# A change to a kernel

A Trainium2 kernel in Tile for eight cores. Each change is traced through the code before it is run; then its result is given, and at the end why.

## The inputs

From the reference program:

~~~python
kernel_name = 'mk_prb_d2_jaxref_r8_b97779'
~~~

The reference program's inputs, by name, type and shape, before any split over the cores:

~~~text
L0_attn_x: bfloat16 [2, 1024, 256]
L0_attn_Wq: bfloat16 [256, 256]
L0_attn_Wk: bfloat16 [256, 256]
L0_attn_Wv: bfloat16 [256, 256]
L0_attn_Wp: bfloat16 [256, 256]
L0_attn_bp: bfloat16 [256]
L0_ffn_W_fc: bfloat16 [1024, 256]
L0_ffn_W_proj: bfloat16 [256, 1024]
L1_attn_wq_a: bfloat16 [192, 256]
L1_attn_q_a_ln_w: bfloat16 [192]
L1_attn_wq_b: bfloat16 [3072, 192]
L1_attn_wkv_a: bfloat16 [128, 256]
L1_attn_kv_a_ln_w: bfloat16 [64]
L1_attn_wkv_b: bfloat16 [4096, 64]
L1_attn_wo: bfloat16 [256, 2048]
L1_ffn_w1: bfloat16 [704, 256]
L1_ffn_w2: bfloat16 [704, 256]
L1_ffn_w3: bfloat16 [256, 704]
~~~

## The kernel

This version passes the check below.

~~~python
import numpy as np
import ml_dtypes
import concourse.bass as bass
from concourse import mybir, masks
CORES = ("core_a", "core_b", "hbm")
G = [list(range(8))]
L0_SHIFT = 50.0
L1_SHIFT = 0.0
SUM_LO, SUM_HI = 1e-31, 1e35
MASKED = -3e38
QK_SCALE = 192.0 ** -0.5
F32_EPS = 1.1920929e-07
def input_shard_spec():
    return {
        "L0_attn_x": (None, CORES, None),
        "L0_attn_Wp": (None, None),
        "L0_ffn_W_fc": (CORES, None),
        "L0_ffn_W_proj": (None, CORES),
        "L1_attn_wq_a": (CORES, None),
        "L1_attn_wkv_a": (CORES, None),
        "L1_attn_wq_b": (CORES, None),
        "L1_attn_wkv_b": (CORES, None),
        "L1_attn_wo": (None, CORES),
        "L1_ffn_w1": (CORES, None),
        "L1_ffn_w2": (CORES, None),
        "L1_ffn_w3": (CORES, None),
    }
def rope_tables():
    inv = 1.0 / 10000.0 ** (np.arange(0, 64, 2, dtype=np.float32) / 64)
    f = np.arange(1024, dtype=np.float32)[:, None] * inv[None, :]
    emb = np.concatenate([f, f], axis=-1)
    return np.cos(emb), np.sin(emb)
def core_table():
    cos, sin = rope_tables()
    tab = np.zeros((8, 128, 658), np.float32)
    ji = np.arange(128)
    for r in range(8):
        pos = 128 * (ji // 16) + 16 * r + ji % 16
        tab[r, :, 0:128] = np.tile(cos[pos].T, (2, 1))
        tab[r, :, 128:256] = np.tile(sin[pos].T, (2, 1))
        tab[r, :, 256:320] = cos[pos]
        s = sin[pos].copy()
        s[:, :32] *= -1.0
        tab[r, :, 320:384] = s
        key = np.arange(128)
        tab[r, :, 384:400] = ((16 * r + np.arange(16))[None, :] >= key[:, None])
        tab[r, :, 400] = 128 * (ji // 16) + 16 * r
        tab[r, :, 401] = ji % 16
        tab[r, :, 402:530] = (key[None, :] >= key[:, None])
        tab[r, :, 530:658] = np.eye(128)
    return tab.astype(ml_dtypes.bfloat16)
def perm_table():
    m = np.zeros((64, 128), np.float32)
    for d in range(32):
        m[2 * d, d] = 1.0
        m[2 * d + 1, 32 + d] = 1.0
        m[2 * d + 1, 64 + d] = -1.0
        m[2 * d, 96 + d] = 1.0
    return m.astype(ml_dtypes.bfloat16)
def kernel(tc, ins, outs):
    nc = tc.nc
    dt = mybir.dt.bfloat16
    f32 = mybir.dt.float32
    A = mybir.ActivationFunctionType
    ALU = mybir.AluOpType
    AX = mybir.AxisListType
    out = outs[0]
    V, S, P, T = nc.vector, nc.scalar, nc.gpsimd, nc.tensor
    tab_d = nc.inline_tensor(core_table(), name="core_tab")
    perm_d = nc.inline_tensor(perm_table(), name="perm_tab")
    iota_d = nc.inline_tensor(np.arange(1024, dtype=np.float32), name="iota_tab")
    row_d = nc.inline_tensor((np.arange(128)[:, None] + 128 * np.arange(8)[None, :]).astype(np.float32), name="row_tab")
    with tc.sbuf_pool(name="sb", bufs=1) as sb, tc.sbuf_pool(name="wk", bufs=2) as wk, \
            tc.sbuf_pool(name="pt", bufs=6) as pt, \
            tc.psum_pool(name="psS", bufs=2) as psS, tc.psum_pool(name="psA", bufs=2) as psA, \
            tc.psum_pool(name="psG", bufs=2) as psG, tc.manual_schedule():
        made = {}
        def tile(shape, name, dtype=dt):
            if name not in made:
                made[name] = sb.tile(shape, dtype, name=name)
            return made[name]
        def gps(shape, dtype=f32):
            return psG.tile(shape, dtype, name="g")
        def bcast(dst, src, pattern, kind="repeat", **kw):
            with tc.collective(replica_groups=G, shared_outs=[dst], sems=1) as cc:
                inc = cc.remote_dma_broadcast_einops(dst, src, remote_sem=cc.sems[0], **{kind: pattern}, **kw)
                cc.wait_inc(cc.sems[0], inc, acquire=[dst])
        def load(eng, shape, name, src):
            t = tile(shape, name)
            eng.dma_start(out=t[:], in_=src)
            return t
        wqkv = tile([128, 3, 2, 256], "wqkv")
        def load_w(eng, i, n):
            eng.dma_start(out=wqkv[:, i], in_=ins["L0_attn_" + n].rearrange("(c p) e -> p c e", p=128))
        wqb = ins["L1_attn_wq_b"].rearrange("(h d) r -> d h r", d=192)
        x_own = load(nc.sync, [128, 2, 256], "x_own", ins["L0_attn_x"].rearrange("b p e -> p b e"))
        ident = load(S, [128, 128], "ident", tab_d[0, :, 530:658])
        load_w(S, 0, "Wk")
        load_w(nc.sync, 1, "Wq")
        load_w(nc.sync, 2, "Wv")
        wfp = tile([128, 512], "wfp")
        nc.sync.dma_start(out=wfp[:, 0:256], in_=ins["L0_ffn_W_fc"][:, :])
        nc.sync.dma_start(out=wfp[:, 256:512].rearrange("p (c e) -> p c e", c=2), in_=ins["L0_ffn_W_proj"].rearrange("(c p) e -> p c e", p=128))
        wo = load(nc.sync, [128, 2, 256], "wo", ins["L1_attn_wo"].rearrange("(c p) e -> p c e", p=128))
        wkvb = load(nc.sync, [128, 2, 2, 64], "wkvb", ins["L1_attn_wkv_b"].rearrange("(h k d) c -> d h k c", h=2, d=128))
        wqbn = load(nc.sync, [128, 2, 192], "wqbn", wqb[0:128])
        wqbp = load(nc.sync, [64, 2, 192], "wqbp", wqb[128:192])
        perm = load(nc.sync, [64, 128], "perm", perm_d[:, :])
        qw = load(nc.sync, [96, 2], "qw", ins["L1_attn_q_a_ln_w"].rearrange("(c p) -> p c", p=96))
        wqkva = tile([40, 256], "wqkva")
        nc.sync.dma_start(out=wqkva[0:16], in_=ins["L1_attn_wkv_a"][:, :])
        nc.sync.dma_start(out=wqkva[16:40], in_=ins["L1_attn_wq_a"][:, :])
        tri = load(nc.sync, [128, 128], "tri", tab_d[0, :, 402:530])
        w12 = tile([88, 2, 256], "w12")
        nc.sync.dma_start(out=w12[:, 0], in_=ins["L1_ffn_w1"][:, :])
        nc.sync.dma_start(out=w12[:, 1], in_=ins["L1_ffn_w2"][:, :])
        w3 = load(nc.sync, [32, 704], "w3", ins["L1_ffn_w3"][:, :])
        wp = load(nc.sync, [128, 2, 256], "wp", ins["L0_attn_Wp"].rearrange("(c p) e -> p c e", p=128))
        bp = load(nc.sync, [128, 256], "bp", ins["L0_attn_bp"][:].partition_broadcast(128))
        kvw = load(nc.sync, [128, 64], "kvw", ins["L1_attn_kv_a_ln_w"][:].partition_broadcast(128))
        pid = nc.sync.partition_id()
        tab = load(nc.sync, [128, 402], "tab", tab_d[bass.ds(pid, 1), :, 0:402].rearrange("o p f -> (o p) f"))
        negh = tile([128, 4], "negh", f32)
        P.memset(negh[:], -0.5)
        hot = tile([128, 512], "hot")
        V.memset(hot[:], 0.0)
        ones = tile([128, 128], "ones")
        V.memset(ones[:], 1.0)
        heater = [psA.tile([128, 512], f32, name="acc")]
        quiet = []
        def heat(n, spare=None):
            for _ in range(0 if quiet else n):
                T.matmul(heater[0][:] if spare is None else spare[:, 0], hot[:, 0:128], hot[:], start=True, stop=True)
        heat(5)
        shift0 = tile([128, 1], "shift0", f32)
        V.memset(shift0[:], -L0_SHIFT)
        sh1 = tile([128, 1], "sh1", f32)
        V.memset(sh1[:], -L1_SHIFT)
        warm = tile([128, 1], "warm", f32)
        S.activation(warm[:], shift0[:], A.Exp)
        vtk = tile([128, 2, 16, 32], "vtk")
        Vt = tile([128, 8, 4, 32], "Vt")
        packD = tile([128, 1024], "packD")
        packC = tile([128, 192], "packC")
        def rsqrt(out_, in_):
            P.tensor_tensor(out_, in_, negh[0:in_.shape[0], 0:in_.shape[1]], ALU.pow)
        def ln_stats(x, nm):
            st = tile([128, 2, 6], nm + "st", f32)
            mv = tile([128, 2, 2], nm + "mv", f32)
            rs = tile([128, 2], nm + "rs", f32)
            for b in range(2):
                V.bn_stats(st[:, b], x[:, b])
            for b in range(2):
                V.bn_aggr(mv[:, b], st[:, b])
            V.tensor_scalar(rs[:], mv[:, :, 1], 1e-5, None, ALU.add)
            rsqrt(rs[:], rs[:])
            return mv, rs
        def ln_apply(x, y, mv, rs):
            for b in range(2):
                V.tensor_scalar(y[:, b], x[:, b], mv[:, b, 0:1], rs[:, b:b + 1], ALU.subtract, ALU.mult)
        def layernorm(x, y, nm):
            ln_apply(x, y, *ln_stats(x, nm))
        def transpose2(y, yT):
            ps = gps([128, 2, 256], dt)
            for kc in range(2):
                for b in range(2):
                    T.transpose(ps[:, kc, 128 * b:128 * b + 128], y[:, b, 128 * kc:128 * kc + 128], ident[:])
            V.tensor_copy(yT[:], ps[:])
        xm = tile([128, 2, 256], "xm")
        bcast(xm[:].rearrange("p b e -> p (b e)"), x_own[:].rearrange("p b e -> p (b e)"), "R (S i) f -> S (R i) f", "rearrange")
        wq = tile([128, 512], "wq")
        packA = tile([128, 512], "packA")
        allA = tile([128, 8, 512], "allA")
        gsum = tile([128, 4], "gsum", f32)
        gall = tile([128, 8, 4], "gall", f32)
        packB = tile([128, 80], "packB")
        allB = tile([128, 8, 2, 40], "allB")
        allD = tile([128, 8, 1024], "allD")
        allC1 = tile([128, 4, 8, 88], "allC1")
        allC2 = tile([128, 8, 6, 32], "allC2")
        wpT = tile([128, 2, 256], "wpT")
        woT = tile([128, 2, 256], "woT")
        xnm = tile([128, 2, 256], "xnm")
        xnmT = tile([128, 2, 256], "xnmT")
        h2 = tile([128, 8, 256], "h2")
        x1 = tile([128, 2, 256], "x1", f32)
        x1b = tile([128, 2, 256], "x1b", f32)
        def ternary(w, n, q, nm):
            sc = tile([128, n], nm + "sc", f32)
            scb = tile([128, n], nm + "scb")
            th = tile([128, 2, n], nm + "th")
            g = tile([128, 3, 64 * n], nm + "g")
            wv = w.rearrange("p (n k) -> p n k", k=64)
            b3 = [128, n, 64]
            gv = g[:].rearrange("p t (n k) -> p t n k", k=64)
            V.tensor_reduce(sc[:], wv, axis=AX.X, op=ALU.add, apply_absolute_value=True)
            V.tensor_scalar(scb[:], sc[:], 1.0 / 64, None, ALU.mult)
            V.tensor_scalar(scb[:], scb[:], 1e-8, None, ALU.max)
            V.tensor_scalar(th[:, 0], scb[:], 0.5, None, ALU.mult)
            V.tensor_scalar(th[:, 1], scb[:], -0.5, None, ALU.mult)
            V.tensor_tensor(gv[:, 0], wv, th[:, 0].unsqueeze(2).to_broadcast(b3), ALU.is_gt)
            V.tensor_tensor(gv[:, 1], wv, th[:, 1].unsqueeze(2).to_broadcast(b3), ALU.is_lt)
            V.tensor_tensor(gv[:, 2], gv[:, 0], gv[:, 1], ALU.subtract)
            V.tensor_tensor(q.rearrange("p (n k) -> p n k", k=64), gv[:, 2], scb[:].unsqueeze(2).to_broadcast(b3), ALU.mult)
        def transposed(dst, blocks, eng):
            ps = gps([128, 2, 256], dt)
            for kc in range(2):
                for o in range(2):
                    T.transpose(ps[:, kc, 128 * o:128 * o + 128], blocks(kc, o), ident[:])
            if eng is S:
                S.activation(dst, ps[:], A.Copy)
            else:
                V.tensor_copy(dst, ps[:])
        xT0 = tile([128, 2, 256], "xT0")
        transposed(xT0[:], lambda kc, o: x_own[:, o, 128 * kc:128 * kc + 128], V)
        mv0, rs0 = ln_stats(x_own, "ln0")
        heat(1)
        wT = tile([128, 2, 3, 256], "wT")
        def weightT(i):
            transposed(wT[:, :, i], lambda kc, o: wqkv[:, i, o, 128 * kc:128 * kc + 128], S)
        P.memset(vtk[:], 1.0)
        P.memset(packD[:, 256:1024], 0.0)
        P.memset(packC[:], 0.0)
        kvo = tile([128, 8, 2, 65], "kvo")
        P.memset(kvo[:, :, :, 64:65], 1.0)
        okc = tile([128, 2], "okc", f32)
        onecol = tile([128, 1], "onecol", f32)
        V.memset(onecol[:], 1.0)
        def count_safe(col, sums, tmp):
            V.tensor_scalar(tmp, sums, SUM_LO, None, ALU.is_ge)
            V.scalar_tensor_tensor(tmp, sums, SUM_HI, tmp, ALU.is_le, ALU.mult, accum_out=okc[:, col:col + 1])
        weightT(0)
        weightT(1)
        pkq = psS.tile([128, 2, 512], f32, name="S")
        pcs = psS.tile([128, 2, 512], f32, name="S")
        cs = tile([128, 3, 256], "cs")
        for kc in range(2):
            T.matmul(pcs[:, 0], ones[:], wT[:, kc, 0:2], start=(kc == 0), stop=(kc == 1))
        S.activation(cs[:, 0:2], pcs[:, 0].rearrange("p (k o) -> p k o", k=2), A.Copy)
        for b in range(2):
            for kc in range(2):
                T.matmul(pkq[:, b], xT0[:, kc, 128 * b:128 * b + 128], wT[:, kc, 0:2], start=(kc == 0), stop=(kc == 1))
        weightT(2)
        nmr = tile([128, 2], "nmr", f32)
        V.scalar_tensor_tensor(nmr[:], mv0[:, :, 0], -1.0, rs0[:], ALU.mult, ALU.mult)
        tb = tile([128, 2, 3, 256], "tb")
        kf = tile([128, 2, 16, 16], "kf", f32)
        ktk = tile([128, 2, 16, 32], "ktk")
        qtk = tile([128, 2, 16, 32], "qtk")
        def j16(ap):
            return ap.rearrange("p (j d) -> p j d", d=16)
        def centred(dst, src, b, i):
            V.scalar_tensor_tensor(dst, j16(src), rs0[:, b:b + 1], j16(tb[:, b, i]), ALU.mult, ALU.add)
        for b in range(2):
            V.tensor_scalar(tb[:, b, 0:2], cs[:, 0:2], nmr[:, b:b + 1], None, ALU.mult)
            centred(kf[:, b], pkq[:, b, 0:256], b, 0)
            S.activation(ktk[:, b, :, 0:16], kf[:, b], A.Copy)
            P.tensor_tensor(ktk[:, b, :, 16:32], kf[:, b], ktk[:, b, :, 0:16], ALU.subtract)
            centred(qtk[:, b, :, 0:16], pkq[:, b, 256:512], b, 1)
            S.activation(qtk[:, b, :, 16:32], qtk[:, b, :, 0:16], A.Copy)
        pv = psA.tile([128, 2, 256], f32, name="acc")
        pcv = gps([128, 256])
        for kc in range(2):
            T.matmul(pcv[:], ones[:], wT[:, kc, 2], start=(kc == 0), stop=(kc == 1))
        S.activation(cs[:, 2], pcv[:], A.Copy)
        for b in range(2):
            for kc in range(2):
                T.matmul(pv[:, b], xT0[:, kc, 128 * b:128 * b + 128], wT[:, kc, 2], start=(kc == 0), stop=(kc == 1))
        QT = tile([128, 1024], "QT")
        KT = tile([128, 1024], "KT")
        VT = tile([128, 1024], "VT")
        def heads(src, dst, j0, j1, copy, wide=False):
            ps = psS.tile([128, 2, 16, 64], dt, name="S")[:, 0] if wide else gps([128, 16, 64], dt)[:]
            for b in range(2):
                for j in range(j0, j1):
                    for hh in range(2):
                        h = 2 * b + hh
                        T.transpose(ps[32 * h:32 * h + 32, j - j0], src[64 * hh:64 * hh + 64, b, j, :],
                                    ident[64 * hh:64 * hh + 64, 64 * hh:64 * hh + 64])
            copy(dst[:].rearrange("p (t j) -> p j t", j=16)[:, j0:j1], ps[:, 0:j1 - j0])
        qwf = tile([96, 2], "qwf", f32)
        P.tensor_copy(qwf[:], qw[:])
        def prep_out():
            transposed(woT[:], lambda hd, oc: wo[:, oc, 128 * hd:128 * hd + 128], S)
            ps = gps([128, 2, 40], dt)
            for k in range(2):
                T.transpose(ps[:, k], wqkva[:, 128 * k:128 * k + 128], ident[0:40, 0:40])
            S.activation(packB[:], ps[:].rearrange("p k m -> p (k m)"), A.Copy)
        def prep_q(ck):
            ps = gps([96, 384])
            for hd in range(2):
                T.matmul(ps[:, 64 - 64 * hd:128 - 64 * hd], wqbn[:, hd, 96 * ck:96 * ck + 96], wkvb[:, hd, 0, :], start=True, stop=True)
            for hd in range(2):
                T.matmul(ps[:, 128:384].rearrange("p (k h c) -> p k h c", k=2, h=2)[:, :, hd, :],
                         wqbp[:, hd, 96 * ck:96 * ck + 96], perm[:].rearrange("p (k c) -> p k c", k=2), start=True, stop=True)
            S.activation(packD[0:96, 256 + 384 * ck:256 + 384 * ck + 384], ps[:], A.Copy, scale=qwf[:, ck:ck + 1])
        ln1 = ln_stats(xm, "ln1")
        prep_out()
        heads(qtk, QT, 0, 16, S.copy, True)
        heads(ktk, KT, 0, 8, V.tensor_copy, True)
        ln_apply(xm, xnm, *ln1)
        heads(ktk, KT, 8, 16, V.tensor_copy)
        for ck in range(2):
            prep_q(ck)
        transpose2(xnm, xnmT)
        def bg_vtk(b):
            V.tensor_scalar(tb[:, b, 2], cs[:, 2], nmr[:, b:b + 1], None, ALU.mult)
            centred(vtk[:, b, :, 0:16], pv[:, b], b, 2)
        def bg_VT():
            heads(vtk, VT, 0, 16, V.tensor_copy)
        def bg_Vt():
            for half in range(2):
                ps = gps([128, 4, 128], dt)
                for k in range(4):
                    T.transpose(ps[:, k], VT[:, 512 * half + 128 * k:512 * half + 128 * k + 128], ident[:])
                V.tensor_copy(Vt[:, 4 * half:4 * half + 4].rearrange("p k h d -> p k (h d)"), ps[:])
        def bg_packA():
            ps = gps([128, 4, 128], dt)
            for k in range(2):
                T.transpose(ps[:, k], wq[:, 128 * k:128 * k + 128], ident[:])
                T.transpose(ps[:, 2 + k], wq[:, 256 + 128 * k:384 + 128 * k], ident[:])
            V.tensor_copy(packA[:], ps[:].rearrange("p a b -> p (a b)"))
        def bg_wcomb():
            ps = gps([128, 256])
            for hd in range(2):
                T.matmul(ps[64 * hd:64 * hd + 64, :], wkvb[:, hd, 1, :], woT[:, hd, :], start=True, stop=True)
            S.activation(packD[:, 0:256], ps[:], A.Copy)
        gather = tc.collective(replica_groups=G, shared_outs=[allB[:], allA[:], allD[:], gall[:]], sems=4)
        cc = gather.__enter__()
        def share(k, dst, src):
            inc = cc.remote_dma_broadcast_einops(dst, src, remote_sem=cc.sems[k], repeat="R p f -> S p R f")
            cc.wait_inc(cc.sems[k], inc, acquire=[dst])
        w12q = tile([88, 2, 256], "w12q")
        w12g = tile([88, 2, 256], "w12g")
        w3q = tile([32, 704], "w3q")
        w3g = tile([32, 704], "w3g")
        packW = tile([128, 4, 88], "packW")
        gs1 = tile([128, 4], "gs1", f32)
        gth = tile([128, 2, 3], "gth", f32)
        ones32 = tile([128, 128], "ones32", f32)
        fr = tile([128, 2], "fr", f32)
        hold = {}
        def bg_gsum():
            V.memset(gsum[:], 0.0)
            V.memset(ones32[:], 1.0)
            V.tensor_reduce(gsum[0:88, 0:2], w12[:], axis=AX.X, op=ALU.add, apply_absolute_value=True)
            V.tensor_reduce(gsum[0:32, 2:3], w3[:], axis=AX.X, op=ALU.add, apply_absolute_value=True)
        def bg_share():
            share(2, allA[:], packA[:])
            share(0, allB[:].rearrange("p r k m -> p r (k m)"), packB[:])
            share(1, allD[:], packD[:])
        def bg_share2():
            share(3, gall[:], gsum[:])
            gather.__exit__(None, None, None)
        def bg_wpT():
            transposed(wpT[:], lambda kc, oc: wp[:, oc, 128 * kc:128 * kc + 128], V)
        def bg_gs1():
            V.tensor_reduce(gs1[:], gall[:].rearrange("p r k -> p k r"), axis=AX.X, op=ALU.add)
        def bg_gth():
            ps = gps([128, 4])
            T.matmul(ps[:], ones32[:], gs1[:], start=True, stop=True)
            V.tensor_scalar(gth[:, 0], ps[:, 0:3], 1.0 / (704 * 256), 1e-8, ALU.mult, ALU.add)
            V.tensor_scalar(gth[:, 1], gth[:, 0], -0.5, None, ALU.mult)
            V.tensor_scalar(gth[:, 0], gth[:, 0], 0.5, None, ALU.mult)
        def bg_w12():
            for i in range(2):
                V.tensor_scalar(w12g[:, i], w12[:, i], gth[0:88, 1, i:i + 1], None, ALU.is_lt)
                V.scalar_tensor_tensor(w12q[:, i], w12[:, i], gth[0:88, 0, i:i + 1], w12g[:, i], ALU.is_gt, ALU.subtract)
        def bg_w3():
            V.tensor_scalar(w3g[:], w3[:], gth[0:32, 1, 2:3], 0.5, ALU.is_lt, ALU.mult)
            V.tensor_scalar(w3q[:], w3[:], gth[0:32, 0, 2:3], 0.5, ALU.is_gt, ALU.mult)
            V.tensor_tensor(w3q[:], w3q[:], w3g[:], ALU.subtract)
        def bg_packW():
            ps = gps([128, 352], dt)
            for i in range(2):
                for kc in range(2):
                    T.transpose(ps[:, 176 * i + 88 * kc:176 * i + 88 * kc + 88], w12q[:, i, 128 * kc:128 * kc + 128], ident[0:88, 0:88])
            V.tensor_copy(packW[:].rearrange("p k m -> p (k m)"), ps[:])
        def bg_packC():
            ps = gps([128, 192], dt)
            for k in range(6):
                n = 128 if k < 5 else 64
                T.transpose(ps[0:n, 32 * k:32 * k + 32], w3q[:, 128 * k:128 * k + n], ident[0:32, 0:32])
            V.tensor_copy(packC[:, 0:160], ps[:, 0:160])
            V.tensor_copy(packC[0:64, 160:192], ps[0:64, 160:192])
        def bg_shareC():
            with tc.collective(replica_groups=G, shared_outs=[allC1[:], allC2[:]], sems=1) as cc:
                inc = 0
                for k in range(4):
                    inc += cc.remote_dma_broadcast_einops(allC1[:, k], packW[:, k], remote_sem=cc.sems[0], repeat="R p f -> S p R f")
                inc += cc.remote_dma_broadcast_einops(allC2[:].rearrange("p r k m -> p r (k m)"), packC[:], remote_sem=cc.sems[0], repeat="R p f -> S p R f")
                cc.wait_inc(cc.sems[0], inc, acquire=[allC1[:], allC2[:]])
        def bg_hid(r2):
            ps = gps([128, 2, 256])
            for u in range(2):
                r = 2 * r2 + u
                for kc in range(2):
                    T.matmul(ps[:, u], allA[:, r, 128 * kc:128 * kc + 128], xnmT[:, kc, :], start=(kc == 0), stop=(kc == 1))
            sl = slice(2 * r2, 2 * r2 + 2)
            hr = wk.tile([128, 2, 256], dt, name="hr")
            V.tensor_scalar(hr[:], ps[:], 0.0, None, ALU.max)
            V.tensor_tensor(h2[:, sl], hr[:], hr[:], ALU.mult)
        def bg_gram():
            ps = gps([128, 2, 128])
            for b in range(2):
                for r in range(8):
                    hb = h2[:, r, 128 * b:128 * b + 128]
                    T.matmul(ps[:, b], hb, hb, start=(r == 0), stop=(r == 7))
            gj = tile([128, 128], "gj", f32)
            for b in range(2):
                V.scalar_tensor_tensor(gj[:], ps[:, b], 1.0 / 1024, ident[:], ALU.mult, ALU.mult, accum_out=fr[:, b:b + 1])
            V.tensor_scalar(fr[:], fr[:], F32_EPS, None, ALU.add)
            rsqrt(fr[:], fr[:])
        def bg_proj(b):
            if b == 0:
                hold["proj"] = gps([128, 2, 256])
            ps = hold["proj"]
            for r in range(8):
                T.matmul(ps[:, b], h2[:, r, 128 * b:128 * b + 128], allA[:, r, 256:512], start=(r == 0), stop=(r == 7))
        xb = tile([128, 2, 256], "xb", f32)
        def bg_bias():
            P.tensor_tensor(xb[:], xm[:], bp[:].unsqueeze(1).to_broadcast([128, 2, 256]), ALU.add)
        def bg_x1():
            for b in range(2):
                V.scalar_tensor_tensor(x1b[:, b], hold["proj"][:, b], fr[:, b:b + 1], xb[:, b], ALU.mult, ALU.add)
        ctxS = tile([128, 8, 128], "ctxS")
        steps = [(c, kb) for c in range(2) for kb in range(4 * c + 4)]
        accs = {}
        ptiles = {}
        def scores0(s):
            c, kb = steps[s]
            o = max(0, 128 * kb - 512 * c)
            n = 512 - o
            p = pt.tile([128, 4, 512], dt, name="p")
            ptiles[s] = p
            for hp in range(2):
                st = psS.tile([128, 2, 512], f32, name="S")
                for u in range(2):
                    h = 2 * hp + u
                    T.matmul(st[:, u, 0:n], KT[32 * h:32 * h + 32, 128 * kb:128 * kb + 128],
                             QT[32 * h:32 * h + 32, 512 * c + o:512 * c + 512], start=True, stop=True)
                S.activation(p[:, 2 * hp:2 * hp + 2, 0:n], st[:, :, 0:n], A.Exp, bias=shift0[:], scale=0.25)
                if s == 11:
                    V.tensor_tensor(p[:, 2 * hp:2 * hp + 2, 0:128], p[:, 2 * hp:2 * hp + 2, 0:128],
                                    tri[:].unsqueeze(1).to_broadcast([128, 2, 128]), ALU.mult)
                elif kb >= 4 * c:
                    P.affine_select(p[:, 2 * hp:2 * hp + 2, 0:128], p[:, 2 * hp:2 * hp + 2, 0:128], pattern=[[0, 2], [1, 128]],
                                    compare_op=ALU.is_ge, fill=0.0, base=0, channel_multiplier=-1)
        def values0(s):
            c, kb = steps[s]
            o = max(0, 128 * kb - 512 * c)
            n = 512 - o
            if kb == 0:
                accs[c] = psA.tile([128, 512], f32, name="acc")
            acc = accs[c]
            p = ptiles.pop(s)
            for h in range(4):
                T.matmul(acc[32 * h:32 * h + 32, o:512], Vt[:, kb, h, :], p[:, h, 0:n],
                         start=(kb == 0), stop=(kb == 4 * c + 3))
            if kb == 4 * c + 3:
                (S.copy if c else V.tensor_copy)(ctxS[:, :, 64 * c:64 * c + 64].rearrange("p s (j i) -> p j s i", i=16),
                                                 acc[:].rearrange("p (j s i) -> p j s i", j=4, s=8))
        S_, V_ = scores0, values0
        S_(0)
        bg_wcomb()
        ternary(wfp[:], 8, wq[:], "t")
        S_(1)
        bg_vtk(0)
        bg_packA()
        bg_share()
        bg_vtk(1)
        S_(2)
        S_(3)
        bg_VT()
        S_(4)
        bg_Vt()
        S_(5)
        V_(0)
        V_(1)
        bg_hid(0)
        S_(6)
        V_(2)
        V_(3)
        bg_hid(1)
        S_(7)
        V_(4)
        bg_hid(2)
        V_(5)
        bg_gsum()
        bg_share2()
        S_(8)
        bg_hid(3)
        V_(6)
        S_(9)
        V_(7)
        bg_gram()
        S_(10)
        bg_proj(0)
        V_(8)
        S_(11)
        bg_proj(1)
        bg_gs1()
        bg_bias()
        V_(9)
        bg_wpT()
        V_(10)
        V_(11)
        bg_x1()
        heat(6)
        def exact_rows(lhsT, rhs, pos, scale, values):
            st = psS.tile([128, 2, 512], f32, name="S")
            for u in range(2):
                T.matmul(st[:, u], lhsT, rhs[u], start=True, stop=True)
            xs = pt.tile([128, 2, 512], f32, name="p")
            xpq = pt.tile([128, 2, 8, 128], dt, name="p")
            xp, xpT = xpq[:, 0], xpq[:, 1]
            mx = tile([128, 1], "mx", f32)
            V.tensor_scalar(xs[:], tile([128, 2, 512], "iota", f32)[:], pos, MASKED, ALU.is_gt, ALU.mult)
            V.tensor_tensor(xs[:], st[:], xs[:], ALU.add)
            V.tensor_reduce(mx[:], xs[:].rearrange("p u k -> p (u k)"), axis=AX.X, op=ALU.max)
            V.tensor_scalar(mx[:], mx[:], -scale, None, ALU.mult)
            S.activation(xp.rearrange("p j k -> p (j k)"), xs[:].rearrange("p u k -> p (u k)"), A.Exp, bias=mx[:], scale=scale)
            ps = gps([128, 8, 128], dt)
            for j in range(8):
                T.transpose(ps[:, j], xp[:, j], ident[:])
            V.tensor_copy(xpT, ps[:])
            ps = gps([128, values[0].shape[-1]])
            for j in range(8):
                T.matmul(ps[:], xpT[:, j], values[j], start=(j == 0), stop=(j == 7))
            return ps
        def exact0():
            nc.sync.dma_start(out=tile([128, 2, 512], "iota", f32)[:].rearrange("p u k -> p (u k)"), in_=iota_d[:].partition_broadcast(128))
            rows = load_f32(row_d)
            xo = tile([128, 4, 32], "xo")
            xr = tile([128, 1], "xr", f32)
            for qb in range(8):
                for h in range(4):
                    hs = slice(32 * h, 32 * h + 32)
                    ps = exact_rows(QT[hs, 128 * qb:128 * qb + 128], [KT[hs, 512 * u:512 * u + 512] for u in range(2)],
                                    rows[:, qb:qb + 1], 0.25, [Vt[:, j, h, :] for j in range(8)])
                    V.reciprocal(xr[:], ps[:, 16:17])
                    V.tensor_scalar(xo[:, h], ps[:], xr[:], None, ALU.mult)
                ps = gps([128, 128], dt)
                T.transpose(ps[:], xo[:].rearrange("p h d -> p (h d)"), ident[:])
                V.tensor_copy(ctxS[:, :, 16 * qb:16 * qb + 16], ps[:].rearrange("p (s i) -> p s i", i=16))
        def load_f32(src):
            t = tile([128, 8], "rows", f32)
            nc.sync.dma_start(out=t[:], in_=src[:, :])
            return t
        p1 = []
        def after_attention(exact):
            ctxR = tile([128, 8, 128], "ctxR")
            if not exact:
                heater[0] = psA.tile([128, 512], f32, name="acc")
            bcast(ctxR[:], ctxS[:], "R p S f -> S p R f", "rearrange")
            if not exact:
                bg_gth()
                bg_w12()
                bg_packW()
                bg_w3()
                bg_packC()
            if not exact:
                for k in range(4):
                    pp = pt.tile([128, 2, 8, 128], dt, name="p")
                    for u in range(2):
                        j = 2 * k + u
                        if j:
                            P.memset(pp[:, u, :, 0:16 * j], 0.0)
                        p1.append(pp[:, u])
            ctx = tile([128, 2, 8, 2, 16], "ctx")
            rc = tile([128, 8, 4], "rc", f32)
            ps = gps([128, 8, 4, 32], dt)
            for k in range(8):
                T.transpose(ps[:, k].rearrange("p h d -> p (h d)"), ctxR[:, k], ident[:])
            sums0 = ps[:, :, :, 16]
            V.reciprocal(rc[:], sums0)
            for b in range(2):
                V.tensor_tensor(ctx[:, b], ps[:, :, 2 * b:2 * b + 2, 0:16],
                                rc[:, :, 2 * b:2 * b + 2].unsqueeze(3).to_broadcast([128, 8, 2, 16]), ALU.mult)
            if not exact:
                count_safe(0, sums0, tile([128, 8, 4], "oks", f32)[:])
            heat(3)
            ctxT = tile([128, 2, 2, 128], "ctxT")
            for b in range(2):
                ps = gps([128, 2, 128], dt)
                for kc in range(2):
                    T.transpose(ps[:, kc], ctx[:, b, 4 * kc:4 * kc + 4].rearrange("p r h d -> p (r h d)"), ident[:])
                (V.tensor_copy if b == 0 else S.copy)(ctxT[:, b], ps[:])
            xc = tile([128, 2, 256], "xc")
            st1 = tile([128, 2, 6], "st1", f32)
            mv1 = tile([128, 2, 2], "mv1", f32)
            v1 = tile([128, 2], "v1", f32)
            rs1 = tile([128, 2], "rs1", f32)
            xcT = tile([128, 2, 256], "xcT")
            for b in range(2):
                ps = gps([128, 256])
                for kc in range(2):
                    T.matmul(ps[:], ctxT[:, b, kc], wpT[:, kc, :], start=(kc == 0), stop=(kc == 1))
                V.tensor_tensor(x1[:, b], ps[:], x1b[:, b], ALU.add)
                V.bn_stats(st1[:, b], x1[:, b])
                V.bn_aggr(mv1[:, b], st1[:, b])
                V.tensor_scalar(xc[:, b], x1[:, b], mv1[:, b, 0:1], None, ALU.subtract)
            heat(7)
            V.tensor_scalar(v1[:], mv1[:, :, 1], 1e-5, None, ALU.add)
            rsqrt(rs1[:], v1[:])
            ps = gps([128, 2, 256], dt)
            for b in range(2):
                for kc in range(2):
                    T.transpose(ps[:, kc, 128 * b:128 * b + 128], xc[:, b, 128 * kc:128 * kc + 128], ident[:])
            heat(2)
            V.tensor_copy(xcT[:], ps[:])
            lat = [psA.tile([128, 512], f32, name="acc"), gps([128, 512])]
            for lo, hi, o0 in ((0, 16, 0), (16, 40, 128)):
                for b in range(2):
                    for kc in range(2):
                        T.matmul(lat[b][:, o0:o0 + 8 * (hi - lo)], xcT[:, kc, 128 * b:128 * b + 128], allB[:, :, kc, lo:hi],
                                 start=(kc == 0), stop=(kc == 1))
            heat(8)
            ktok = tile([128, 2, 128], "ktok")
            qn = tile([128, 2, 192], "qn")
            ss = tile([128, 4], "ss", f32)
            rr = tile([128, 4], "rr", f32)
            junk = tile([128, 192], "junk")
            tr = tile([128, 2, 128], "tr")
            for b in range(2):
                V.tensor_scalar(tr[:, b], tab[:, 256:384], rs1[:, b:b + 1], None, ALU.mult)
            S.activation(junk[:, 0:64], lat[0][:, 0:64], A.Square, scale=0.125, accum_out=ss[:, 0:1])
            S.activation(junk[:], lat[0][:, 128:320], A.Square, scale=192.0 ** -0.5, accum_out=ss[:, 2:3])
            qst = tile([128, 2, 6], "qst", f32)
            qmv = tile([128, 2, 2], "qmv", f32)
            V.bn_stats(qst[:, 0], lat[1][:, 0:64])
            V.bn_stats(qst[:, 1], lat[1][:, 128:320])
            V.bn_aggr(qmv[:, 0], qst[:, 0])
            V.bn_aggr(qmv[:, 1], qst[:, 1])
            ssv = ss[:].rearrange("p (k b) -> p k b", k=2)[:, :, 1]
            V.tensor_tensor(ssv, qmv[:, :, 0], qmv[:, :, 0], ALU.mult)
            V.tensor_tensor(ssv, ssv, qmv[:, :, 1], ALU.add)
            V.scalar_tensor_tensor(rr[:].rearrange("p (k b) -> p k b", k=2), v1[:].unsqueeze(1).to_broadcast([128, 2, 2]), 1e-6,
                                   ss[:].rearrange("p (k b) -> p k b", k=2), ALU.mult, ALU.add)
            rsqrt(rr[:], rr[:])
            ka = tile([128, 2, 64], "ka")
            kb_ = tile([128, 2, 64], "kb_")
            for b in (1, 0):
                kp = lat[b][:, 64:128].rearrange("p (n t) -> p t n", t=2)
                V.tensor_tensor(ka[:, b].rearrange("p (t n) -> p t n", t=2), kp, tr[:, b, 0:64].rearrange("p (t n) -> p t n", t=2), ALU.mult)
                for t in range(2):
                    V.tensor_tensor(kb_[:, b, 32 * t:32 * t + 32], kp[:, 1 - t], tr[:, b, 64 + 32 * t:96 + 32 * t], ALU.mult)
            V.tensor_tensor(ktok[:, :, 0:64], ka[:], kb_[:], ALU.add)
            for b in (1, 0):
                V.scalar_tensor_tensor(ktok[:, b, 64:128], lat[b][:, 0:64], rr[:, b:b + 1], kvw[:], ALU.mult, ALU.mult)
            kTl = tile([128, 2, 128], "kTl")
            ps = gps([128, 2, 128], dt)
            for b in range(2):
                T.transpose(ps[:, b], ktok[:, b], ident[:])
            V.tensor_copy(kTl[:], ps[:])
            kvl = tile([128, 2, 64], "kvl")
            V.tensor_copy(kvl[:], ktok[:, :, 64:128])
            for b in range(2):
                S.activation(qn[:, b], lat[b][:, 128:320], A.Copy, scale=rr[:, 2 + b:3 + b])
            kTg = tile([128, 8, 2, 128], "kTg")
            kvg = tile([128, 8, 2, 64], "kvg")
            with tc.collective(replica_groups=G, shared_outs=[kTg[:], kvg[:]], sems=2) as cc:
                inc = cc.remote_dma_broadcast_einops(kTg[:].rearrange("p r b t -> p r (b t)"), kTl[:].rearrange("p b t -> p (b t)"),
                                                     remote_sem=cc.sems[0], repeat="R p f -> S p R f")
                cc.wait_inc(cc.sems[0], inc, acquire=[kTg[:]])
                inc = cc.remote_dma_broadcast_einops(kvg[:].rearrange("p j b c -> p j (b c)"), kvl[:].rearrange("p b c -> p (b c)"),
                                                     remote_sem=cc.sems[1], repeat="R (j i) f -> S (R i) j f", sizes={"i": 16})
                cc.wait_inc(cc.sems[1], inc, acquire=[kvg[:]])
            if not exact:
                bg_shareC()
            qlT = tile([96, 2, 256], "qlT")
            ps = gps([96, 2, 256], dt)
            for b in range(2):
                for ck in range(2):
                    T.transpose(ps[:, ck, 128 * b:128 * b + 128], qn[:, b, 96 * ck:96 * ck + 96], ident[:])
            V.tensor_copy(qlT[:, 0], ps[:, 0])
            S.activation(qlT[:, 1], ps[:, 1], A.Copy)
            heat(2)
            kTA = tile([128, 2, 8, 128], "kTA")
            kTB = tile([128, 2, 8, 128], "kTB")
            def key_blocks(b):
                src = kTg[:, :, b, :].rearrange("p r (j i) -> p j r i", i=16)
                S.copy(kTB[0:64, b].rearrange("p j (r i) -> p j r i", i=16), src[64:128])
                V.tensor_copy(kTA[:, b].rearrange("p j (r i) -> p j r i", i=16), src)
                V.tensor_copy(kTB[64:128, b], kTA[0:64, b])
                P.tensor_copy(kvo[:, :, b, 0:64], kvg[:, :, b, :])
            qT = tile([128, 2, 2, 8, 128], "qT")
            cossin = tab[:, 0:256].rearrange("p (k t) -> p k t", k=2).unsqueeze(2).to_broadcast([128, 2, 2, 128])
            wqv = allD[0:96, :, 256:1024].rearrange("p r (k m) -> p r k m", k=2)
            def queries(b, c, early=False):
                if early:
                    st = psS.tile([128, 2, 512], f32, name="S")
                    psp = st[:, 0].rearrange("p (k u t) -> p k u t", k=2, u=2)
                    psa = gps([128, 2, 128])[:]
                else:
                    psp = gps([128, 2, 2, 128])[:]
                    psa = gps([128, 2, 128])[:]
                Rs = slice(2 * c, 2 * c + 2)
                for k in range(3):
                    for u in range(2):
                        for ck in range(2):
                            T.matmul(psp[:, k, u] if k < 2 else psa[:, u], wqv[:, 2 * c + u, ck, (128 + 128 * k) % 384:(128 + 128 * k) % 384 + 128],
                                     qlT[:, ck, 128 * b:128 * b + 128], start=(ck == 0), stop=(ck == 1))
                if early:
                    yield
                c12 = wk.tile([128, 2, 2, 128], dt, name="c12")
                V.tensor_tensor(c12[:], psp, cossin, ALU.mult)
                S.activation(qT[0:64, 1, b, Rs, :], psa[0:64], A.Copy)
                S.activation(qT[64:128, 0, b, Rs, :], psa[64:128], A.Copy)
                V.tensor_tensor(qT[0:64, 0, b, Rs, :], c12[0:64, 0], c12[0:64, 1], ALU.add)
                V.tensor_tensor(qT[64:128, 1, b, Rs, :], c12[64:128, 0], c12[64:128, 1], ALU.add)
                yield
            hid = tile([128, 6, 256], "hid")
            def ffn_chunk(k):
                n = 128 if k < 5 else 64
                ps = gps([128, 2, 256])
                for i in range(2):
                    for kc in range(2):
                        T.matmul(ps[0:n, i], allC1[:, 2 * i + kc].rearrange("p r m -> p (r m)")[:, 128 * k:128 * k + n], xlT[:, kc, :],
                                 start=(kc == 0), stop=(kc == 1))
                th = wk.tile([128, 256], f32, name="th")
                S.activation(th[0:n], ps[0:n, 0], A.Tanh, scale=0.5)
                V.scalar_tensor_tensor(hid[0:n, k], th[0:n], 1.0, ps[0:n, 1], ALU.add, ALU.mult)
            def ffn_out(b):
                ps = gps([128, 256])
                for k in range(6):
                    n = 128 if k < 5 else 64
                    T.matmul(ps[:], hid[0:n, k, 128 * b:128 * b + 128], allC2[0:n, :, k, :], start=(k == 0), stop=(k == 5))
                add_out(b, ps)
            xT = tile([128, 8, 2, 128], "xT")
            sums1 = tile([128, 4, 2, 4], "sums1", f32)
            ob = tile([128, 2, 256], "ob")
            bad = tile([1, 1], "bad", f32)
            bads = tile([1, 8, 1], "bads", f32)
            anybad = tile([1, 1], "anybad", mybir.dt.int32)
            og = tile([128, 2, 8, 256], "og")
            of = out.rearrange("b (j p) e -> p j b e", p=128)
            parts = [0, 0]
            def add_out(b, ps):
                parts[b] += 1
                if parts[b] < 3:
                    V.tensor_tensor(x1[:, b], ps[:], x1[:, b], ALU.add)
                else:
                    V.tensor_tensor(ob[:, b], ps[:], x1[:, b], ALU.add)
                    with tc.collective(replica_groups=G, shared_outs=[og[:, b], bads[:]], sems=3) as cc:
                        if b == 1 and not exact:
                            inc = cc.remote_dma_broadcast_einops(bads[:], bad[:], remote_sem=cc.sems[2], repeat="R p f -> S p R f")
                            cc.wait_inc(cc.sems[2], inc, acquire=[bads[:]])
                        for k in range(2):
                            half = og[:, b, 4 * k:4 * k + 4]
                            inc = cc.remote_dma_broadcast_einops(half, ob[64 * k:64 * k + 64, b], remote_sem=cc.sems[k],
                                                                 repeat="R (j i) f -> S (R i) j f", sizes={"i": 16})
                            cc.wait_inc(cc.sems[k], inc, acquire=[half])
                    for k in range(2):
                        nc.sync.dma_start(out=of[:, 4 * k:4 * k + 4, b, :], in_=og[:, b, 4 * k:4 * k + 4])
            def attn_out(b, q4):
                ps = gps([128, 256])
                for R in range(4 * q4, 4 * q4 + 4):
                    T.matmul(ps[:], xT[:, R, b, :], allD[:, R, 0:256], start=(R == 4 * q4), stop=(R == 4 * q4 + 3))
                add_out(b, ps)
            def run(g):
                for _ in g:
                    pass
            first = [queries(0, c, True) for c in range(2)]
            for g in first:
                next(g)
            key_blocks(0)
            for g in first:
                run(g)
            xl = tile([128, 2, 256], "xl")
            xlT = tile([128, 2, 256], "xlT")
            def bg_xl():
                for b in range(2):
                    V.tensor_scalar(xl[:, b], xc[:, b], rs1[:, b:b + 1], None, ALU.mult)
            work = {
                2: [lambda: run(queries(0, 2)), bg_xl], 4: [lambda: run(queries(0, 3))], 5: [lambda: transpose2(xl, xlT)], 6: [lambda: ffn_chunk(0)],
                10: [lambda: run(queries(1, 0))], 12: [lambda: run(queries(1, 1))], 13: [lambda: key_blocks(1)], 14: [lambda: ffn_chunk(1)],
                15: [lambda: ffn_chunk(2)], 18: [lambda: run(queries(1, 2))], 20: [lambda: run(queries(1, 3))], 21: [lambda: ffn_chunk(3)],
                22: [lambda: ffn_chunk(4)], 23: [lambda: ffn_chunk(5)], 27: [lambda: ffn_out(0)], 28: [lambda: ffn_out(1)],
            }
            m16 = tab[:, 384:400].unsqueeze(1).to_broadcast([128, 8, 16])
            def normalise(b, q4, aa):
                last = b == 1 and q4 == 1
                rc1 = wk.tile([128, 2, 4], f32, name="rc1")
                xn = wk.tile([128, 4, 2, 64], dt, name="xn")
                for u in range(2):
                    V.reciprocal(rc1[:, u], aa[u][:, :, 64])
                    if last and u == 1:
                        for k in range(4):
                            S.activation(xn[:, k, u, :], aa[u][:, k, 0:64], A.Copy, scale=rc1[:, u, k:k + 1])
                    else:
                        V.tensor_tensor(xn[:, :, u, :], aa[u][:, :, 0:64], rc1[:, u].unsqueeze(2).to_broadcast([128, 4, 64]), ALU.mult)
                    V.tensor_copy(sums1[:, 2 * b + q4, u], aa[u][:, :, 64])
                if last:
                    count_safe(1, sums1[:], tile([128, 4, 2, 4], "okt", f32)[:])
                    okn = tile([128, 1], "okn", f32)
                    V.tensor_tensor(okn[:], okc[:, 0:1], okc[:, 1:2], ALU.add)
                    heat(4, psS.tile([128, 2, 512], f32, name="S"))
                yield
                if last:
                    pst = [gps([128, 2, 128], dt) for _ in range(2)]
                    for k in range(4):
                        T.transpose(pst[k // 2][:, k % 2], xn[:, k].rearrange("p u c -> p (u c)"), ident[:])
                    pn = psS.tile([128, 2, 512], f32, name="S")
                    T.matmul(pn[0:1, 0, 0:1], okn[:], onecol[:], start=True, stop=True)
                    V.tensor_copy(xT[:, 4 * q4:4 * q4 + 2, b, :], pst[0][:])
                    S.copy(xT[:, 4 * q4 + 2:4 * q4 + 4, b, :], pst[1][:])
                    V.tensor_scalar(bad[:], pn[0:1, 0, 0:1], 128.0 * 64 - 0.5, None, ALU.is_lt)
                    heat(2, psS.tile([128, 2, 512], f32, name="S"))
                else:
                    ps = gps([128, 4, 128], dt)
                    for k in range(4):
                        T.transpose(ps[:, k], xn[:, k].rearrange("p u c -> p (u c)"), ident[:])
                    V.tensor_copy(xT[:, 4 * q4:4 * q4 + 4, b, :], ps[:])
                yield
                attn_out(b, q4)
                yield
            steps1 = [(b, q4, j) for b in range(2) for q4 in range(2) for j in (0, 7, 1, 6, 2, 5, 3, 4)]
            acc1 = {}
            pend = []
            def scores1(s):
                b, q4, j = steps1[s]
                n = 128 - 16 * j
                st = psS.tile([128, 2, 512], f32, name="S")
                sv = st[:, :, 0:4 * n].rearrange("p u (h q) -> p u h q", q=n)
                for u, kk in enumerate((kTA, kTB)):
                    T.matmul(sv[:, u], kk[:, b, j, :], qT[:, u, b, 4 * q4:4 * q4 + 4, 16 * j:128], start=True, stop=True)
                p = p1[j]
                S.activation(p[:, :, 16 * j:128].rearrange("p (u h) q -> p u h q", u=2), sv, A.Exp, bias=sh1[:], scale=QK_SCALE)
                V.tensor_tensor(p[:, :, 16 * j:16 * j + 16], p[:, :, 16 * j:16 * j + 16], m16, ALU.mult)
            def values1(s):
                b, q4, j = steps1[s]
                if j == 0:
                    acc1[b, q4] = (psA.tile([128, 4, 65], f32, name="acc"), psA.tile([128, 4, 65], f32, name="acc"))
                aa = acc1[b, q4]
                p = p1[j]
                for h in range(8):
                    T.matmul(aa[h // 4][:, h % 4], p[:, h], kvo[:, j, b, :], start=(j == 0 and h % 4 == 0), stop=(j == 4 and h % 4 == 3))
                if j == 4:
                    g = normalise(b, q4, aa)
                    next(g)
                    pend.append(g)
            if exact:
                for s in sorted(work):
                    for f in work[s]:
                        f()
                own = tile([128, 1], "own", f32)
                V.tensor_tensor(own[:], tab[:, 400:401], tab[:, 401:402], ALU.add)
                xo = tile([128, 2, 64], "xo1")
                xr = tile([128, 1], "xr", f32)
                for b in range(2):
                    for R in range(8):
                        for u, kk in enumerate((kTA, kTB)):
                            ps = exact_rows(qT[:, u, b, R, :], [kk[:, b, 4 * v:4 * v + 4, :] for v in range(2)], own[:], QK_SCALE,
                                            [kvo[:, j, b, :] for j in range(8)])
                            V.reciprocal(xr[:], ps[:, 64:65])
                            V.tensor_scalar(xo[:, u], ps[:, 0:64], xr[:], None, ALU.mult)
                        ps = gps([128, 128], dt)
                        T.transpose(ps[:], xo[:].rearrange("p u c -> p (u c)"), ident[:])
                        V.tensor_copy(xT[:, R, b, :], ps[:])
                    attn_out(b, 0)
                    attn_out(b, 1)
                return
            for s in range(35):
                if s >= 3:
                    values1(s - 3)
                if s < 32:
                    scores1(s)
                if pend and s % 8 != 2 and next(pend[0], 1):
                    pend.pop(0)
                for f in work.get(s, ()):
                    f()
            for g in pend:
                for _ in g:
                    pass
            V.tensor_reduce(anybad[:], bads[:].rearrange("p r k -> p (r k)"), axis=AX.X, op=ALU.max)
            return anybad
        flag = nc.values_load(after_attention(False)[0:1, 0:1], min_val=0, max_val=1)
        with tc.If(flag > 0):
            quiet.append(1)
            exact0()
            after_attention(True)
~~~

## The check

Each version is built for the chip and then run in the instruction-level simulator with its race detector on. The run must end, and the outputs must be finite and agree with the reference within bounds. A version can fail by a data race, a semaphore race, a deadlock, NaN or inf, wrong values, a read of memory that it has not written, or a refusal by the build. The simulator fills memory that was never written with NaN and refuses most reads of bytes that still belong to an earlier tile. Tile gives a tile its slot at its first write; tiles of one tag take their slots in the order in which the code first writes them, while other ready work may be reordered; a deadlock over slots is found when the kernel is built.

## Change 1, to the kernel above

~~~diff
--- before.py
+++ after.py
@@ -298,16 +298,14 @@
         prep_out()
         heads(qtk, QT, 0, 16, S.copy, True)
         heads(ktk, KT, 0, 8, V.tensor_copy, True)
-        ln_apply(xm, xnm, *ln1)
         heads(ktk, KT, 8, 16, V.tensor_copy)
-        for ck in range(2):
-            prep_q(ck)
-        transpose2(xnm, xnmT)
+        prep_q(0)
         def bg_vtk(b):
             V.tensor_scalar(tb[:, b, 2], cs[:, 2], nmr[:, b:b + 1], None, ALU.mult)
             centred(vtk[:, b, :, 0:16], pv[:, b], b, 2)
         def bg_VT():
-            heads(vtk, VT, 0, 16, V.tensor_copy)
+            heads(vtk, VT, 0, 8, S.copy)
+            heads(vtk, VT, 8, 16, V.tensor_copy)
         def bg_Vt():
             for half in range(2):
                 ps = gps([128, 4, 128], dt)
@@ -462,17 +460,25 @@
                                                  acc[:].rearrange("p (j s i) -> p j s i", j=4, s=8))
         S_, V_ = scores0, values0
         S_(0)
-        bg_wcomb()
+        heat(2)
+        ln_apply(xm, xnm, *ln1)
+        transpose2(xnm, xnmT)
         ternary(wfp[:], 8, wq[:], "t")
+        heat(3)
         S_(1)
+        prep_q(1)
+        heat(4)
         bg_vtk(0)
         bg_packA()
         bg_share()
         bg_vtk(1)
         S_(2)
+        bg_wcomb()
+        heat(1)
         S_(3)
         bg_VT()
         S_(4)
+        heat(1)
         bg_Vt()
         S_(5)
         V_(0)
@@ -554,12 +560,6 @@
                 heater[0] = psA.tile([128, 512], f32, name="acc")
             bcast(ctxR[:], ctxS[:], "R p S f -> S p R f", "rearrange")
             if not exact:
-                bg_gth()
-                bg_w12()
-                bg_packW()
-                bg_w3()
-                bg_packC()
-            if not exact:
                 for k in range(4):
                     pp = pt.tile([128, 2, 8, 128], dt, name="p")
                     for u in range(2):
@@ -666,8 +666,6 @@
                 inc = cc.remote_dma_broadcast_einops(kvg[:].rearrange("p j b c -> p j (b c)"), kvl[:].rearrange("p b c -> p (b c)"),
                                                      remote_sem=cc.sems[1], repeat="R (j i) f -> S (R i) j f", sizes={"i": 16})
                 cc.wait_inc(cc.sems[1], inc, acquire=[kvg[:]])
-            if not exact:
-                bg_shareC()
             qlT = tile([96, 2, 256], "qlT")
             ps = gps([96, 2, 256], dt)
             for b in range(2):
@@ -773,11 +771,15 @@
                 for b in range(2):
                     V.tensor_scalar(xl[:, b], xc[:, b], rs1[:, b:b + 1], None, ALU.mult)
             work = {
-                2: [lambda: run(queries(0, 2)), bg_xl], 4: [lambda: run(queries(0, 3))], 5: [lambda: transpose2(xl, xlT)], 6: [lambda: ffn_chunk(0)],
-                10: [lambda: run(queries(1, 0))], 12: [lambda: run(queries(1, 1))], 13: [lambda: key_blocks(1)], 14: [lambda: ffn_chunk(1)],
-                15: [lambda: ffn_chunk(2)], 18: [lambda: run(queries(1, 2))], 20: [lambda: run(queries(1, 3))], 21: [lambda: ffn_chunk(3)],
-                22: [lambda: ffn_chunk(4)], 23: [lambda: ffn_chunk(5)], 27: [lambda: ffn_out(0)], 28: [lambda: ffn_out(1)],
+                2: [lambda: run(queries(0, 2)), bg_xl], 4: [lambda: run(queries(0, 3))], 5: [lambda: transpose2(xl, xlT)],
+                9: [lambda: run(queries(1, 0))], 11: [lambda: run(queries(1, 1))], 12: [lambda: key_blocks(1)],
+                13: [lambda: run(queries(1, 2))], 15: [lambda: run(queries(1, 3))],
+                17: [lambda: ffn_chunk(0)], 18: [lambda: ffn_chunk(1)], 20: [lambda: ffn_chunk(2)],
+                21: [lambda: ffn_chunk(3)], 22: [lambda: ffn_chunk(4)], 23: [lambda: ffn_chunk(5)], 25: [lambda: ffn_out(0)], 28: [lambda: ffn_out(1)],
             }
+            if not exact:
+                for s, f in ((1, bg_gth), (1, bg_w12), (3, bg_packW), (5, bg_w3), (7, bg_packC), (7, bg_shareC)):
+                    work.setdefault(s, []).append(f)
             m16 = tab[:, 384:400].unsqueeze(1).to_broadcast([128, 8, 16])
             def normalise(b, q4, aa):
                 last = b == 1 and q4 == 1
~~~

### Trace

1. The diff, hunk by hunk.
- Hunk 1: `ln_apply`, `transpose2(xnm, xnmT)` and `prep_q(1)` leave the prologue; `prep_q(0)` stays. `bg_VT` becomes two half `heads` calls, on S and then V, each with a psG "g" tile.
- Hunk 2: the three removed calls reappear among the score steps, with extra `heat` calls on `heater[0]` (psA "acc"). `bg_wcomb()` moves from after `S_(0)` to after `S_(2)`.
- Hunk 3: `bg_gth`, `bg_w12`, `bg_packW`, `bg_w3` and `bg_packC` leave the place after the context broadcast.
- Hunk 4: `bg_shareC()` leaves its place after the key collective.
- Hunk 5: the `work` table is renumbered, and the six removed calls enter it at steps 1, 3, 5 and 7, only when not exact.

2. `prep_q` and the norm. `transpose2(xnm, xnmT)` now runs after `S_(0)`, and the first reader of `xnmT` is `bg_hid(0)`, after `V_(1)`. `prep_q(ck)` writes `packD[0:96, 256 + 384 * ck:...]`: columns 256 to 639 for ck=0 and 640 to 1023 for ck=1. `prep_q(1)` stands after `S_(1)` and before `bg_share()`. Both column ranges are written before the send.

3. `bg_VT` halves. Each `gps([128, 16, 64], dt)` holds 16*64*2 = 2048 bytes, one bank. For the second half j runs 8 to 15 and `j - j0` runs 0 to 7; the copy reads `ps[:, 0:8]` into `dst[...][:, 8:16]`. The first half writes j 0 to 7. Together all 16 groups of `VT` are written before `bg_Vt` transposes them. S reads PSUM and writes SBUF, which is legal. Both halves of `vtk` come from `bg_vtk(0)` and `bg_vtk(1)`, which precede it. Closed.

4. Heater slot. psA has two slots: the heater and `pv`. Does a new `heat` touch a slot already given to `accs[0]`? The heater tile is still used by `heat(6)` after `bg_x1()`, so its slot is live throughout in either version. `pv` is last read in `bg_vtk(1)`, before `V_(0)` first writes `accs[0]`; `accs[0]` is copied out in `V_(3)`, before `V_(4)` first writes `accs[1]`. The new matmuls stay inside the heater's bank, with `start=True`, and no engine reads it. Closed.

5. `bg_wcomb` against the send. The function ends with `S.activation(packD[:, 0:256], ps[:], A.Copy)`. The send is inside `bg_share`: `share(1, allD[:], packD[:])`, which reads all 1024 columns. The new call order is `S_(0)`, ..., `S_(1)`, `prep_q(1)`, `heat(4)`, `bg_vtk(0)`, `bg_packA()`, `bg_share()`, `bg_vtk(1)`, `S_(2)`, `bg_wcomb()`. The write of columns 0 to 255 now comes after the read of them in the code.

6. Does something else write those columns first? The other writers are `P.memset(packD[:, 256:1024], 0.0)`, which begins at column 256, and the two `prep_q` activations, which cover 256 to 1023 on rows 0 to 95. No line writes `packD[:, 0:256]` except `bg_wcomb`. The tile has its own name in the `sb` pool with bufs=1, so no earlier tile under that name supplies the bytes.

7. Could the scheduler carry the later write ahead of the send? Dependences are taken from the traced order: a read followed by a write of the same bytes is write-after-read, so the activation in `bg_wcomb` is held until the broadcast has read its source. The automatic ordering preserves the wrong order and makes a data race unlikely. The source of the broadcast therefore has 256 bf16 columns, 512 bytes on each of 128 partitions, that no instruction has written.

8. Where the bytes would go: `allD[:, r, 0:256]` on every core r, read by `attn_out` as `allD[:, R, 0:256]`, the moving operand of the output matmul, then into `x1` or `ob`. No second `share(1, ...)` follows, so the correct `bg_wcomb` result never reaches `allD`. The never-written bytes are NaN in the simulator, so a run that let the send through would put NaN in `allD`.

9. Moved quantiser calls. `bg_gth` at step 1 reads `gs1`, written by `bg_gs1()` before the context; `bg_w12` follows in the same list. `bg_packW` at 3 reads `w12q`; `bg_w3` at 5 and `bg_packC` at 7 follow in order, and `bg_shareC` is last at 7. The first reader of `allC1` is `ffn_chunk(0)` at 17, and `allC2` is read at 25. `packW` columns are all written: 2*176 = 352 = 4*88, from `ps[:]`. The collective carries its own `wait_inc` with both destinations acquired. In the exact pass the calls are absent, and `allC1` and `allC2` keep the first pass's data.

10. Renumbered steps. `queries(1, 0)` and `queries(1, 1)` at 9 and 11 fill heads 0 to 3 of b=1, and `key_blocks(1)` at 12; `scores1(16)` is the first with b=1. `queries(1, 2)` and `queries(1, 3)` come at 13 and 15, before step 24 needs them. `xlT` is written at 5 and read first at 17. Chunks 0 to 5 finish at 23, and `ffn_out(0)` at 25 reads `hid`. Each b still gets three additions. Nothing fails here.

11. Weighing. The only fault found is that of steps 5 to 8, and it holds on every schedule. It is met first where the broadcast reads `packD[:, 0:256]`, long before an output is formed. The forecast is a read of memory never written; NaN reported downstream is the same fault in its second guise.

Verdict before the run: it reads memory that it has not written, or goes out of bounds (chance of passing: 2 in 100).

### Result

The version read memory that it had not written, or went out of bounds.

~~~text
concourse.bass_interp.WorkerFailure: Worker process crashed during simulation: 3 (exit code 1), 4 (exit code 1), 7 (exit code 1)
Worker 3 raised RuntimeError: Attempt to read data for sbuf tensor packD_177 (id: 32) accessed memory that's partially uninitialized
(The other workers' errors are in this exception's `raised`, and on stderr.)
~~~

## Trying a fix

Steps 5 to 8 found it: workers 3, 4 and 7 crashed, and worker 3 names `packD_177` (id 32), the source of `share(1, allD[:], packD[:])`. Its columns 0 to 255 are the uninitialized part. `bg_wcomb()` must stand before `bg_share()`.

~~~diff
--- before.py
+++ after.py
@@ -471,8 +471,8 @@
         bg_vtk(0)
         bg_packA()
+        bg_wcomb()
         bg_share()
         bg_vtk(1)
         S_(2)
-        bg_wcomb()
         heat(1)
         S_(3)
~~~

All 1024 columns of `packD` are now written before the broadcast reads them. `woT` and `wkvb` are ready in the prologue. The one-bank "g" tile of `bg_wcomb` follows that of `bg_packA`, whose copy frees its slot, so no deadlock arises. The remaining risk is a fault in the later quantiser calls or renumbered steps that the crash hid; steps 9 and 10 found none. Chance of passing: 91 in 100.

The patched version passed the check.

The pass confirms that `bg_wcomb()` ahead of `bg_share()` closes the fault, and that the moved quantiser calls and renumbered steps hold together; no run tested those alone, and the patched version was not run on a chip. The patch cures. It gives up only the place after `S_(2)`; the old place after `S_(0)` also precedes the send. The forecast's "whose copy frees its slot" is not exact: `psG` has bufs=2, so the slot of `prep_q(1)`'s tile, freed by its activation, can serve.

## Why change 1 failed

The deciding rule is that a push sends what its source holds when it is read: dependences follow the code's order, so a write that stands later waits for the read instead of feeding it. The rule rests on the code's order and the message. Before the change, `bg_wcomb()` stood right after `S_(0)`, and that position protected the send.

A chip would be harmed too (not run): `allD[:, R, 0:256]` would get whatever SBUF held, and `attn_out` multiplies by it.

The trace in hindsight. Steps 5, 6 and 8 decided it, and they hold, but for one phrase of step 8 that is corrected below: one writer of the range, a send ahead of it, no second send. The failing run agrees with step 7, that the late write was not carried ahead.

Step 4 stands: `steps` gives c=0 four entries, indices 0 to 3, and c=1 eight, so the copy of `accs[0]` is in `V_(3)`. Recounted: 16*64 elements of 2 bytes give 2048 bytes a tile, 352 = 4*88, and the ranges 256 to 639 and 640 to 1023 agree.

Step 8's "on every core r" mixes two things: r is the sender's index in `allD`, and each core holds all eight. Step 10 miscounts in "heads 0 to 3": `Rs = slice(2 * c, 2 * c + 2)` makes the two calls fill the indices R 0 to 3 of `qT`, and each R holds two heads, u=0 and u=1. The order it argues from still holds, and the patched version passed with it.

To carry over. When a call that fills part of a packed buffer is moved in a kernel that sends the whole buffer once, list the writers of every column range and check that each stands before the send.
